# Cross-attention followed by a block-quantised gated feed-forward layer

A Trainium2 kernel in raw Bass, and a series of changes to it. Each change is traced through the code, then its result is given.

The kernel runs three phases, `prepare`, `attend` and `feed_forward`, each with one instruction stream per engine and semaphores as the only order between streams. Most matmul operands are split into a high and a low part: the scalar engine writes the high copy, the vector engine or GpSimd subtracts it to get the low part, and the tensor engine multiplies the pairs into PSUM. `prepare` projects the queries into `q_s`, `attend` walks `UNITS` units of one batch and four heads, projecting keys and values in side banks between the score matmuls, and `feed_forward` steps over `NT` row tiles. Staging buffers such as `qst_hi` and `x2r` are reused once a store semaphore has counted the earlier transfer. PSUM banks are reused once a count from the reading engine has been awaited.

## The inputs

The reference program's inputs, by name, type and shape:

~~~text
x: float32 [8, 224, 512]
ctx_1024: float32 [8, 750, 512]
L0_xattn_wq: float32 [512, 512]
L0_xattn_bq: float32 [512]
L0_xattn_wk: float32 [512, 512]
L0_xattn_bk: float32 [512]
L0_xattn_wv: float32 [512, 512]
L0_xattn_bv: float32 [512]
L0_xattn_wo: float32 [512, 512]
L0_xattn_bo: float32 [512]
L0_ffn_w_gate: float32 [1408, 512]
L0_ffn_w_up: float32 [1408, 512]
L0_ffn_w_down: float32 [512, 1408]
~~~

## The kernel

This version passes the check below. Parts that the changes do not touch are left out, as marked.

~~~python
from contextlib import ExitStack
import concourse.bass as bass
from concourse import mybir
F32 = mybir.dt.float32
F32R = mybir.dt.float32r
ALU = mybir.AluOpType
ACT = mybir.ActivationFunctionType
AX = mybir.AxisListType
P = 128
B, SQ, D = 8, 224, 512
SK = 750
H = 16
DK = D // H
KC = D // P
HG = P // DK
G = H // HG
UNITS = B * G
QT = SQ // 2
KH = 376
K_HALVES = ((0, KH), (KH, SK - KH))
CH = 125
NCH = SK // CH
FF = 1408
FC = FF // P
BLK = 16
NT = B * SQ // P
SLICES = ((0, 512), (512, 512), (1024, 384))
W_ITEMS = 3 * FC
W_BATCH = (W_ITEMS - 1) // B
W_GROUPS = [(2 * (c0 // P) + part * (width // P), 2 * (c0 // P) + (part + 1) * (width // P))
            for c0, width in SLICES for part in range(2)]
GU_GROUPS = len(W_GROUPS)
W_GROUPS += [(2 * FC + n, min(2 * FC + n + 3, 3 * FC)) for n in range(0, FC, 3)]
EARLY_GROUPS, EARLY_ITEMS = 4, 16
EPS = 1e-5
TINY = 1e-12
SCORE_SCALE = float(DK) ** -0.5
STEP = 2.0 ** 22
FLOOR = STEP + 4.0
DOWN = 1.0 - 2.0 ** -23
# ... lines 41 to 52 left out
class Quantiser:
# ... lines 54 to 67 left out
    def scales(self, dve, n, slot, src, width, again=False):
        nb = width // BLK
        s = self.scale[:, slot, 0:nb]
        wait(dve, self.value_ready, n if again else n - 1)
        self.nc.vector.tensor_reduce(self.bmax[:, slot, 0:nb], by_block(src), axis=AX.X, op=ALU.max,
                                     apply_absolute_value=True).then_inc(self.bmax_ready, 1)
# ... lines 74 to 91 left out
    def codes(self, dve, n, width):
# ... lines 93 to 97 left out
        self.nc.vector.scalar_tensor_tensor(out=code, in0=mag, scalar=FLOOR, in1=code, op0=ALU.max,
                                            op1=ALU.subtract).then_inc(self.code_ready, 1)
    def values(self, pool, n, slot, dst, width):
        wait(pool, self.code_ready, n + 1)
        self.nc.gpsimd.tensor_tensor(by_block(dst), by_block(self.code[:, 0:width]),
                                     self.wide(self.scale, slot, width // BLK), ALU.mult
                                     ).then_inc(self.value_ready, 1)
def make_identity(pool, identity, ready):
    pool.memset(identity[:, :], 0.0).then_inc(ready, 1)
    pool.wait_ge(ready, 1)
    pool.affine_select(out=identity[:, :], in_=identity[:, :], compare_op=ALU.not_equal, fill=1.0,
                       base=0, pattern=[[-1, P]], channel_multiplier=1).then_inc(ready, 1)
def prepare(nc, x, wqT, bq, wkT, wvT, w_items, wk_hi, wk_lo, wv_hi, wv_lo, q_s, w_s, kstack, qstack,
            ctxT, ctx_raw):
    with ExitStack() as ctx:
        def sb(name, shape, dt=F32):
            return ctx.enter_context(nc.sbuf_tensor(name, shape, dt))
        def sem(name):
            return ctx.enter_context(nc.semaphore(name))
        X_SLOTS = 3
# ... lines 118 to 128 left out
        t_banks = [ctx.enter_context(nc.psum_tensor(f"t_bank0{i}", [P, 512], F32)) for i in range(2)]
        q_banks = [ctx.enter_context(nc.psum_tensor(f"q_bank{i}", [P, 512], F32)) for i in range(4)]
        w_bank = ctx.enter_context(nc.psum_tensor("w_bank", [P, 512], F32))
# ... lines 132 to 147 left out
        def _(sp):
            xv = x.rearrange("(b t p) d -> b p t d", t=2, p=QT)
            def load_x(b):
                wait(sp, xn_ready, 2 * (b - X_SLOTS + 1))
                sp.dma_start(xt[:, b % X_SLOTS], xv[b]).then_inc(x_loaded[b % X_SLOTS], 16)
            load_x(0)
            for c in range(KC):
                sp.dma_start(wraw[:, 0, c], wqT[c * P:(c + 1) * P, :]).then_inc(wq_loaded[c], 16)
            sp.dma_start(bq_sb[:, :], bq).then_inc(bq_loaded, 16)
            load_x(1)
            load_x(2)
            for k, w in ((1, wkT), (2, wvT)):
                sp.dma_start(wraw[:, k], w.rearrange("(c p) n -> p c n", p=P)).then_inc(w_loaded[k], 16)
            sp.dma_start(wt[:, :], w_items[0]).then_inc(item_loaded, 16)
            sp.dma_start(ctx_raw[:, :, :], ctxT[0].rearrange("(c p) s -> p c s", p=P)
                         ).then_inc(first_ctx_loaded, 16)
            for b in range(B):
                if b + X_SLOTS < B:
                    load_x(b + X_SLOTS)
                for groups in [(0, G)] if b < B - 1 else [(g, g + 1) for g in range(G)]:
                    sp.wait_ge(q_lo_ready, G * b + groups[1])
                    for hl, t in enumerate((qst_hi, qst_lo)):
                        sp.dma_start(q_s[hl, b, groups[0] * P:groups[1] * P].rearrange(
                            "(g p) q -> p g q", p=P), t[:, b % 2, groups[0]:groups[1]].bitcast(F32)
                                     ).then_inc(q_stored[b % 2], 16)
            sp.wait_ge(item_copied, 1)
            sp.dma_start(w_s[0], w_T[:, :, :]).then_inc(item_stored, 16)
            sp.wait_ge(item_stored, 16)
            sp.wait_ge(first_ctx_loaded, 16)
            sp.wait_ge(q_stored[0], 32 * (B // 2))
            sp.wait_ge(q_stored[1], 32 * (B // 2 - 1) + 32 * G)
        @block.gpsimd
        def _(pool):
            make_identity(pool, identity, identity_ready)
            pool.wait_ge(identity_ready, 2)
            pool.memset(kstack[96:P, :, :, :].bitcast(F32), 0.0).then_inc(stack_ready, 1)
            pool.wait_ge(stack_ready, 1)
            pool.memset(qstack[96:P, :, :, :].bitcast(F32), 0.0).then_inc(stack_ready, 1)
            pool.wait_ge(stack_ready, 2)
            pool.memset(kstack[96:98, :, :, :].bitcast(F32), 1.0).then_inc(stack_ready, 1)
            pool.wait_ge(stack_ready, 3)
            quant.ratios(pool, 0, 0, wt[:, :], 512)
            quant.values(pool, 0, 0, wt[:, :], 512)
        @block.scalar
        def _(act):
            def norm(b):
                act.wait_ge(var_ready, b + 1)
                nc.scalar.activation(std[:, :], mv[:, :, 1], ACT.Sqrt).then_inc(std_ready, 1)
            def x_hi(b):
                for t in range(2):
                    act.wait_ge(xT_done, 2 * b + t + 1)
                    nc.scalar.activation(xT_hi[:, b % 2, :, t * QT:(t + 1) * QT],
                                         t_banks[t][:, 0:KC * QT].rearrange("p (c q) -> p c q", c=KC),
                                         ACT.Copy).then_inc(xT_hi_ready, 1)
            def weights_hi(b):
                for n in (2 * b, 2 * b + 1):
                    k, c = divmod(n, KC)
                    act.wait_ge(w_loaded[k + 1], 16)
                    nc.scalar.activation((wk_hi, wv_hi)[k][:, c, :], wraw[:, k + 1, c], ACT.Copy
                                         ).then_inc(w_hi_ready, 1)
            norm(0)
            for c in range(KC):
                act.wait_ge(wq_loaded[c], 16)
                nc.scalar.activation(wq_hi[:, c], wraw[:, 0, c], ACT.Copy).then_inc(wq_hi_ready, 1)
            x_hi(0)
            norm(1)
            act.wait_ge(bq_loaded, 16)
            for b in range(B):
                if b + 2 < B:
                    norm(b + 2)
                if b + 1 < B:
                    x_hi(b + 1)
                for g in range(G):
                    act.wait_ge(q_done, G * b + g + 1)
                    if g == 0:
                        wait(act, q_stored[b % 2], 32 * (b // 2))
                    nc.scalar.activation(qst_hi[:, b % 2, g, :], q_banks[g][:, 0:SQ], ACT.Identity,
                                         bias=bq_sb[:, g:g + 1]).then_inc(q_hi_ready, 1)
                if b < 4:
                    weights_hi(b)
                if b == 3:
                    quant.magnitudes(act, 0, 512)
            act.wait_ge(item_T, 1)
            nc.scalar.activation(w_T[:, :, :], w_bank[:, :].rearrange("p (c q) -> p c q", c=KC), ACT.Copy
                                 ).then_inc(item_copied, 1)
        @block.vector
        def _(dve):
# ... lines 235 to 254 left out
            def x_lo(b):
                for t in range(2):
                    dve.wait_ge(xT_hi_ready, 2 * b + t + 1)
                    s = slice(t * QT, (t + 1) * QT)
                    nc.vector.tensor_tensor(
                        xT_lo[:, b % 2, :, s],
                        t_banks[t][:, 0:KC * QT].rearrange("p (c q) -> p c q", c=KC),
                        xT_hi[:, b % 2, :, s].bitcast(F32), ALU.subtract).then_inc(xT_lo_ready, 1)
            def weights_lo(b):
                for n in (2 * b, 2 * b + 1):
                    k, c = divmod(n, KC)
                    dve.wait_ge(w_hi_ready, n + 1)
                    nc.vector.tensor_tensor((wk_lo, wv_lo)[k][:, c, :], wraw[:, k + 1, c],
                                            (wk_hi, wv_hi)[k][:, c, :].bitcast(F32), ALU.subtract)
            norm(0)
            for c in range(KC):
                dve.wait_ge(wq_hi_ready, c + 1)
                nc.vector.tensor_tensor(wq_lo[:, c], wraw[:, 0, c], wq_hi[:, c].bitcast(F32),
                                        ALU.subtract).then_inc(wq_lo_ready, 1)
            x_lo(0)
            norm(1)
            dve.wait_ge(bq_loaded, 16)
            for b in range(B):
# ... lines 278 to 281 left out
                for g in range(G):
                    dve.wait_ge(q_hi_ready, G * b + g + 1)
                    nc.vector.scalar_tensor_tensor(
                        out=qst_lo[:, b % 2, g, :], in0=q_banks[g][:, 0:SQ], scalar=bq_sb[:, g:g + 1],
                        in1=qst_hi[:, b % 2, g, :].bitcast(F32), op0=ALU.add, op1=ALU.subtract
                    ).then_inc(q_lo_ready, 1)
                if b < 4:
                    weights_lo(b)
                if b == 2:
                    dve.wait_ge(item_loaded, 16)
                    quant.scales(dve, 0, 0, wt[:, :], 512)
                if b == 4:
                    quant.codes(dve, 0, 512)
        @block.tensor
        def _(pe):
            def turn_x(b):
                for t in range(2):
                    pe.wait_ge(xn_ready, 2 * b + t + 1)
                    wait(pe, xT_lo_ready, 2 * b + t - 1)
                    for c in range(KC):
                        last = nc.tensor.transpose(t_banks[t][:, c * QT:(c + 1) * QT],
                                                   xn[:, b % 2, t, c * P:(c + 1) * P],
                                                   identity[0:QT, 0:QT])
                    last.then_inc(xT_done, 1)
            pe.wait_ge(identity_ready, 2)
            turn_x(0)
            for b in range(B):
                if 1 < b + 1 < B:
                    turn_x(b + 1)
                pe.wait_ge(xT_lo_ready, 2 * b + 2)
                if b == 0:
                    pe.wait_ge(wq_lo_ready, KC)
                for g in range(G):
                    wait(pe, q_lo_ready, G * (b - 1) + g + 1)
                    split_products(nc, q_banks[g][:, 0:SQ], [
                        (wq_hi[:, c, g * P:(g + 1) * P], wq_lo[:, c, g * P:(g + 1) * P],
                         xT_hi[:, b % 2, c, :], xT_lo[:, b % 2, c, :]) for c in range(KC)]
                                   ).then_inc(q_done, 1)
                    if b == 0 and g == 1:
                        turn_x(1)
            pe.wait_ge(quant.value_ready, 1)
            for c in range(KC):
                last = nc.tensor.transpose(w_bank[:, c * P:(c + 1) * P], wt[:, c * P:(c + 1) * P],
                                           identity[:, :])
            last.then_inc(item_T, 1)
EARLY = 3
NORM_AT = (3, 4, 4, 4)
def has_early(g, last):
    return not last or g + 2 < G
def unit_plan(g, last):
    pieces = {0: [("K", 0), ("V", 0), ("K", 1), ("V", 1), ("V", 2), ("V", 3), ("V", 4), ("V", 5)],
              1: [("K", 0), ("K", 1), ("T", 0), ("T", 1)],
              2: [("K", 0), ("K", 1), ("T", 2), ("T", 3)],
# ... lines 335 to 342 left out
    for h in range(HG):
        for c in range(NCH // 2):
            if c < 2 - h % 2:
                main += maxima[:1]
                maxima = maxima[1:]
            main.append(("scores", h, c))
            if (h, c) == (HG - 1, 1) and next_unit:
                main.append(("turn",))
        main.append(("head", h))
    assert not maxima
    end = main.index(("turn",)) if next_unit else len(main)
    slots = sum(op[0] in ("max", "scores") for op in main[:end])
    plan, slot = [], 0
    for op in main[:end]:
        plan.append(op)
        if op[0] in ("max", "scores"):
            plan += fills[slot * len(fills) // slots:(slot + 1) * len(fills) // slots]
            slot += 1
    return plan + main[end:], pieces
def attend(nc, ctxT, bk, q_s, w_items, w_s, att_s, wk_hi, wk_lo, wv_hi, wv_lo, kstack, qstack,
           ctx_raw, woT, early_w, wo_raw, wo_loaded, ffw_loaded):
    with ExitStack() as ctx:
        def sb(name, shape, dt=F32):
            return ctx.enter_context(nc.sbuf_tensor(name, shape, dt))
        def sem(name):
            return ctx.enter_context(nc.semaphore(name))
# ... lines 369 to 384 left out
        max_banks = ctx.enter_context(nc.psum_tensor("max_banks", [P, 2, 2, 512], F32))
        score_banks = [ctx.enter_context(nc.psum_tensor(f"score_bank{i}", [P, 512], F32))
                       for i in range(2)]
        max_turned = max_banks[0:4 * HG, 1, 1, KH:KH + QT]
        side_banks = [ctx.enter_context(nc.psum_tensor(f"side_bank{i}", [P, 512], F32))
# ... lines 390 to 407 left out
        K_DMAS, Q_DMAS, M_DMAS = 3 * HG, 3, 2
        AHEAD = 3
        FIRST_PIECES = 2 * AHEAD
# ... lines 411 to 429 left out
        def _(sp):
# ... lines 431 to 438 left out
            def stack_k(g, by_head=None):
                for j in range(HG):
                    for r, part in enumerate((kT_hi, kT_hi, kT_lo)):
                        sp.dma_start(kstack[r * DK:(r + 1) * DK, g, j, :].bitcast(F32),
                                     part[j * DK:(j + 1) * DK, g % 2, :].bitcast(F32)
                                     ).then_inc(by_head[j] if by_head else k_stacked[g], 16)
            def stack_m(g):
                for r in range(2):
# ... lines 447 to 452 left out
            def load_early(g):
                if g == 0:
                    sp.wait_ge(ctx_lo_even, 2 * B)
                    sp.wait_ge(ctx_lo_odd, 2 * B)
                    sp.dma_start(wo_raw, woT.rearrange("(c p) n -> p c n", p=P)
                                 ).then_inc(wo_loaded, 16)
                    sp.wait_ge(k_split, 2 * UNITS)
                    sp.wait_ge(v_ready, NCH * B)
                else:
# ... lines 462 to 473 left out
            for V in range(AHEAD):
                if V == AHEAD - 1:
                    sp.wait_ge(mrow_ready, 1)
                    stack_m(0)
                sp.wait_ge(k_split, 2 * V + 2)
                stack_k(V, first_k_stacked if V == 0 else None)
            def batch(b, last):
# ... lines 481 to 493 left out
                for g in range(G):
# ... lines 495 to 510 left out
                    if not (last and g == G - 1):
                        sp.wait_ge(mrow_ready, v[g]["m"])
                        stack_m((g + 1) % G)
                    if with_k:
                        sp.wait_ge(k_split, v[g]["k"])
                        stack_k(gg)
                    if last:
# ... lines 518 to 524 left out
        def _(pool):
            pool.memset(ones[:, :], 1.0).then_inc(ones_ready, 1)
            pool.wait_ge(ones_ready, 1)
            make_identity(pool, identity, const_ready)
            def split_ctx(b):
                for c in (0, 2):
                    pool.wait_ge(ctx_hi_ready, b * KC + (c + 1))
                    nc.gpsimd.tensor_tensor(ctx_lo[:, c, :], ctx_raw[:, c, :],
                                            ctx_hi[:, c, :].bitcast(F32), ALU.subtract
                                            ).then_inc(ctx_lo_even, 1)
            def half_sums(b, g, h):
                pool.wait_ge(probs_ready, b * 48 + (12 * g + 3 * h + 3))
                nc.gpsimd.tensor_tensor(half_sum[:, h, :], probs[:, h, 0:3 * SQ],
                                        probs[:, h, 3 * SQ:6 * SQ], ALU.add).then_inc(sums_ready, 1)
            pool.wait_ge(const_ready, 2)
            split_ctx(0)
            def batch(b, last):
                for g in range(G):
                    for h in range(HG):
                        k = h - 1 if g == 0 else W_BATCH - 1
                        if k >= 0 and (g == 0 or g == 1 and h == 0):
                            quant.values(pool, b * W_BATCH + k, k % 2, wt[:, k, :], 512)
                        if g == 0:
                            quant.ratios(pool, b * W_BATCH + h, h % 2, wt[:, h, :], 512)
                        if h == 0:
                            wait(pool, pv_done, b * G + g)
                        half_sums(b, g, h)
                    if g == 0 and not last:
                        split_ctx(b + 1)
            batches(pool.Fori, batch)
        @block.scalar
        def _(act):
            def split_ctx(b):
                wait(act, ctx_loaded, b * 16)
                for c in range(KC):
                    nc.scalar.activation(ctx_hi[:, c, :], ctx_raw[:, c, :], ACT.Copy
                                         ).then_inc(ctx_hi_ready, 1)
            def k_hi(g, bank, hh):
                k0, keys = K_HALVES[hh]
                nc.scalar.activation(kT_hi[:, g % 2, k0:k0 + keys], side_banks[bank][:, 0:keys], ACT.Identity,
                                     bias=bk_sb[:, g:g + 1]).then_inc(k_hi_ready, 1)
            def row_of_maxima(V):
                act.wait_ge(mT_done, V + 1)
                nc.scalar.activation(mrow[:, :], max_turned, ACT.Copy
                                     ).then_inc(mrow_ready, 1)
            split_ctx(0)
            act.wait_ge(bk_loaded, 16)
# ... lines 572 to 614 left out
        def _(dve):
# ... lines 616 to 630 left out
            def negate(V):
# ... lines 632 to 639 left out
                nc.vector.scalar_tensor_tensor(out=neg[:, 2 * HG:4 * HG], in0=mx[:, :], scalar=-1.0,
                                               in1=neg_hi[:, :].bitcast(F32), op0=ALU.mult,
                                               op1=ALU.subtract).then_inc(neg_ready, 1)
            def k_lo(g, bank, hh, count):
                dve.wait_ge(k_hi_ready, count)
                k0, keys = K_HALVES[hh]
                nc.vector.scalar_tensor_tensor(out=kT_lo[:, g % 2, k0:k0 + keys],
                                               in0=side_banks[bank][:, 0:keys],
                                               scalar=bk_sb[:, g:g + 1],
                                               in1=kT_hi[:, g % 2, k0:k0 + keys].bitcast(F32),
                                               op0=ALU.add, op1=ALU.subtract).then_inc(k_split, 1)
            def normalise(before, g, b_stored, bank):
                dve.wait_ge(pv_done, before + 1)
                wait(dve, att_ready, before)
                nc.vector.reciprocal(rsum[:, :], side_banks[bank][:, SQ:2 * SQ]).then_inc(rsum_ready, 1)
                dve.wait_ge(rsum_ready, before + 1)
                wait(dve, att_stored[g % 2], b_stored * 32 + 16 * (g // 2))
# ... lines 657 to 663 left out
            V = AHEAD - 1
# ... lines 665 to 713 left out
        def _(pe):
# ... lines 715 to 721 left out
            def early_max_scores(V, g, k_count, q_count, n):
# ... lines 723 to 725 left out
                if n == 1:
                    pe.wait_ge(mrow_ready, V)
                if n < EARLY:
                    max_scores(V, g, *divmod(n, 2))
# ... lines 730 to 737 left out
            def context_ready(b, c):
                pe.wait_ge((ctx_lo_even, ctx_lo_odd)[c % 2], b * 2 + (c // 2 + 1))
            def project_k(g, bank, hh, c):
                k0, keys = K_HALVES[hh]
                return split_products(nc, side_banks[bank][:, 0:keys], [
                    (wk_hi[:, c, g * P:(g + 1) * P], wk_lo[:, c, g * P:(g + 1) * P],
                     ctx_hi[:, c, k0:k0 + keys], ctx_lo[:, c, k0:k0 + keys])],
                    start=c == 0, stop=c == KC - 1)
            def project_v(n, bank, c):
                s = slice(n * CH, (n + 1) * CH)
                return split_products(nc, side_banks[bank][0:CH, :], [
                    (ctx_hi[:, c, s], ctx_lo[:, c, s], wv_hi[:, c, :], wv_lo[:, c, :])],
                    start=c == 0, stop=c == KC - 1)
            def turn_maxima(V):
                pe.wait_ge(neg_ready, V + 1)
                wait(pe, mrow_ready, V)
                nc.tensor.transpose(max_turned, neg[:, :], identity[0:QT, 0:QT]
                                    ).then_inc(mT_done, 1)
            pe.wait_ge(const_ready, 2)
            def first_keys(V, hh, c):
                if c == 0:
                    wait(pe, k_split, 2 * V + hh - 1)
                if V == 0 and hh == 0:
                    context_ready(0, c)
# ... lines 762 to 768 left out
            pe.wait_ge(q_stacked[0], 16 * Q_DMAS)
            for h in range(HG):
                pe.wait_ge(first_k_stacked[h], 16 * K_DMAS // HG)
                for t in range(2):
                    max_scores(0, 0, h, t)
                    first_keys(AHEAD - 1, h // 2, 2 * (h % 2) + t)
            turn_maxima(0)
            for n in range(EARLY):
                early_max_scores(1, 1, k_count(0, 1), 16 * Q_DMAS, n)
            def batch(b, last):
                for g in range(G):
                    plan, pieces = plans[g, last]
                    left = [None, None]
# ... lines 782 to 786 left out
                    for op, *at in plan:
# ... lines 788 to 794 left out
                        elif op == "fill":
                            n, kind, k, quarter = at
                            bank = side(g, n, last)
                            if quarter == 0:
                                wait(pe, *left[bank])
                            if kind == "K":
                                if k == 0 and g == 1:
# ... lines 802 to 814 left out
                            if kind == "T" or quarter == KC - 1:
                                last_mm.then_inc(piece_done, 1)
                        elif op == "turn":
                            turn_maxima(b * G + (g + 1))
                    bank = products_bank(g, last)
                    wait(pe, *left[bank])
                    if g == 0:
                        pe.wait_ge(v_ready, b * NCH + NCH)
                    for c in range(NCH):
# ... lines 824 to 831 left out
                        for h in range(HG):
                            nc.tensor.matmul(side_banks[bank][h * DK:(h + 1) * DK, 0:SQ],
                                             v_sb[:, c, g * P + h * DK:g * P + (h + 1) * DK],
                                             probs[:, h, c * SQ:(c + 1) * SQ],
                                             start=(c == 0), stop=(c == NCH - 1))
                    pe.wait_ge(sums_ready, b * 16 + (4 * g + 4))
                    for c in range(3):
                        for h in range(HG):
                            last_mm = nc.tensor.matmul(side_banks[bank][h * DK:(h + 1) * DK, SQ:2 * SQ],
                                                       ones[:, :], half_sum[:, h, c * SQ:(c + 1) * SQ],
                                                       start=(c == 0), stop=(c == 2))
                    last_mm.then_inc(pv_done, 1)
            batches(pe.Fori, batch)
def feed_forward(nc, x, bo, bv, att_s, w_s, x2_s, out, early_w, raw_buf, wo_raw, wo_loaded, w_loaded):
    with ExitStack() as ctx:
        def sb(name, shape, dt=F32):
            return ctx.enter_context(nc.sbuf_tensor(name, shape, dt))
        def sem(name):
            return ctx.enter_context(nc.semaphore(name))
# ... lines 851 to 864 left out
        gu_banks = ctx.enter_context(nc.psum_tensor("gu_banks", [P, 2, 2, 512], F32))
        o_bank = ctx.enter_context(nc.psum_tensor("o_bank", [P, 512], F32))
        t_banks = [ctx.enter_context(nc.psum_tensor(f"t_bank{i}", [P, 512], F32)) for i in range(2)]
        d_bank = ctx.enter_context(nc.psum_tensor("d_bank", [P, 512], F32))
# ... lines 869 to 881 left out
        d_done, out_ready, out_stored = sem("d_done"), sem("out_ready"), sem("out_stored")
        def lo_items(first, end):
            if end <= EARLY_ITEMS:
                return early_w[:, first:end]
            return late_lo[:, first - EARLY_ITEMS:end - EARLY_ITEMS]
        def number(i):
            return isinstance(i, int)
        def has_o(i):
            return not number(i) or i + 2 < NT
        def has_gu(i):
            return not number(i) or 0 <= i + 1 < NT
        def has_d(i):
            return not number(i) or i >= 0
# ... lines 895 to 918 left out
        def _(sp):
            def load_weights(k):
                first, end = W_GROUPS[k]
                sp.dma_start(lo_items(first, end).bitcast(F32),
                             w_s[first:end].rearrange("n p c q -> p n c q")
                             ).then_inc(w_loaded[k], 16)
            def load_att(rows):
                sp.dma_start(att_lo[:, :, :].bitcast(F32), att_s[:, bass.ds(rows, P)].rearrange(
                    "(c p) q -> p c q", p=P)).then_inc(att_in, 16)
            sp.dma_start(bv_sb[:, :], bv).then_inc(bv_loaded, 16)
            load_att(0)
            sp.dma_start(bo_sb[:, :], bo[None, :].to_broadcast((P, D))).then_inc(bo_loaded, 16)
            sp.dma_start(xb[:, :], x[0:P, :]).then_inc(x_in, 16)
            for k in range(EARLY_GROUPS, GU_GROUPS):
                load_weights(k)
            def step(i, par):
                snap = (lambda v: v) if number(i) else sp.snap
                before_row, row, x2_row, next_row = [snap((i + n) * P) for n in (-1, 0, 2, 3)]
                outs, tiles = snap(i + 0), snap(i + 3)
                out_bytes, x2_rows_stored = snap(i * 16), snap(i * 16 + 16)
                if not number(i) or i > 0:
                    sp.wait_ge(out_ready, outs)
                    sp.dma_start(out[bass.ds(before_row, P), :], x2r[:, :]).then_inc(out_stored, 16)
                if has_next(i):
                    sp.wait_ge(o_done, tiles)
                    load_att(next_row)
                if has_o(i):
                    sp.wait_ge(x2_ready, tiles)
                    sp.dma_start(x2_s[bass.ds(x2_row, P), :], x2[:, :]).then_inc(x2_stored, 16)
                if has_next(i):
                    sp.dma_start(xb[:, :], x[bass.ds(next_row, P), :]).then_inc(x_in, 16)
                if has_d(i):
                    sp.wait_ge(x2_stored, x2_rows_stored)
                    wait(sp, out_stored, out_bytes)
                    sp.dma_start(x2r[:, :], x2_s[bass.ds(row, P), :]).then_inc(x2_in, 16)
                if number(i) and i == -2:
                    for k in range(GU_GROUPS, len(W_GROUPS)):
                        load_weights(k)
            steps(sp.Fori, step)
            sp.wait_ge(out_ready, NT)
            sp.dma_start(out[(NT - 1) * P:NT * P, :], x2r[:, :]).then_inc(out_stored, 16)
            sp.wait_ge(out_stored, 16 * NT)
            sp.wait_ge(x2_stored, 16 * NT)
        @block.gpsimd
        def _(pool):
            make_identity(pool, identity, identity_ready)
            pool.wait_ge(bo_loaded, 16)
            def add_bias(t):
                pool.wait_ge(x_in, t * 16 + 16)
                nc.gpsimd.tensor_tensor(xb[:, :], xb[:, :], bo_sb[:, :], ALU.add
                                        ).then_inc(xb_ready, 1)
            add_bias(0)
            def step(i, par):
                if has_d(i):
                    quant.ratios(pool, h_item(i), 0, hbuf[:, par, :], FF)
                    quant.values(pool, h_item(i), 0, hbuf[:, par, :], FF)
                if has_o(i):
                    quant.ratios(pool, y_item(i), 1, y[:, :], D)
                    quant.values(pool, y_item(i), 1, y[:, :], D)
                if has_next(i):
                    add_bias(i + 3)
            steps(pool.Fori, step)
        @block.scalar
        def _(act):
            act.wait_ge(wo_loaded, 16)
            def output_weights_hi(chunks):
                for c in chunks:
                    nc.scalar.activation(wo_hi[:, c, :], wo_raw[:, c, :], ACT.Copy
                                         ).then_inc(wo_hi_ready, 1)
            output_weights_hi((0, 1))
            act.wait_ge(bv_loaded, 16)
            def attention_hi(t):
                act.wait_ge(att_in, t * 16 + 16)
                for c in range(KC):
                    nc.scalar.activation(att_hi[:, c, :], att_lo[:, c, :].bitcast(F32), ACT.Identity,
                                         bias=bv_sb[:, c:c + 1]).then_inc(att_hi_ready, 1)
            def hi_of(group, bank, dst):
                act.wait_ge(T_done, group + 1)
                n = dst.shape[1]
                nc.scalar.activation(dst, t_banks[bank][:, 0:n * P].rearrange("p (c q) -> p c q", c=n),
                                     ACT.Copy).then_inc(T_hi_ready, 1)
            def h_hi(i, n):
                c0, width = SLICES[n]
                hi_of(h_group(i, n), h_bank(i, n), hT_hi[:, c0 // P:(c0 + width) // P, :])
            def silu(i, n):
# ... lines 1004 to 1006 left out
                nc.scalar.activation(sil[:, n % 2, 0:width], gu_banks[:, n % 2, 0, 0:width], ACT.Silu
                                     ).then_inc(sil_ready, 1)
            def weights_hi(groups):
                for k in groups:
                    act.wait_ge(w_loaded[k], 16)
                    first, end = W_GROUPS[k]
                    nc.scalar.activation(w_hi[:, first:end], lo_items(first, end).bitcast(F32),
                                         ACT.Copy).then_inc(w_hi_ready, 1)
            attention_hi(0)
            output_weights_hi((2, 3))
            weights_hi([0])
            def step(i, par):
                if number(i) and i == 0:
                    weights_hi(range(GU_GROUPS, GU_GROUPS + 2))
                if has_d(i):
                    quant.magnitudes(act, h_item(i), FF)
                if has_o(i):
                    act.wait_ge(var_ready, i + 3)
                    nc.scalar.activation(std[:, :], mv[:, 1:2], ACT.Sqrt).then_inc(std_ready, 1)
                if number(i) and i == -1:
                    weights_hi(range(EARLY_GROUPS, GU_GROUPS))
                if has_gu(i):
                    silu(i, 0)
                if number(i) and i == 0:
                    weights_hi([GU_GROUPS + 2])
                if has_o(i):
                    quant.magnitudes(act, y_item(i), D)
                if has_gu(i):
                    silu(i, 1)
                if number(i) and i == 0:
                    weights_hi(range(GU_GROUPS + 3, len(W_GROUPS)))
                if has_d(i):
                    h_hi(i, 0)
                    h_hi(i, 1)
                if has_gu(i):
                    silu(i, 2)
                if has_d(i):
                    h_hi(i, 2)
                if has_o(i):
                    hi_of(y_group(i), y_bank(i), yT_hi[:, :, :])
                if has_next(i):
                    attention_hi(i + 3)
                if number(i) and i == -2:
                    weights_hi(range(1, EARLY_GROUPS))
            steps(act.Fori, step)
        @block.vector
        def _(dve):
            def output_weights_lo(chunks):
                for c in chunks:
                    dve.wait_ge(wo_hi_ready, c + 1)
                    nc.vector.tensor_tensor(wo_lo[:, c, :], wo_raw[:, c, :], wo_hi[:, c, :].bitcast(F32),
                                            ALU.subtract).then_inc(wo_lo_ready, 1)
            output_weights_lo((0, 1))
            dve.wait_ge(bv_loaded, 16)
            def attention_lo(t):
                for c in range(KC):
                    dve.wait_ge(att_hi_ready, t * KC + (c + 1))
                    nc.vector.scalar_tensor_tensor(
                        out=att_lo[:, c, :], in0=att_lo[:, c, :].bitcast(F32),
                        scalar=bv_sb[:, c:c + 1], in1=att_hi[:, c, :].bitcast(F32),
                        op0=ALU.add, op1=ALU.subtract).then_inc(att_lo_ready, 1)
            def residual(i):
                dve.wait_ge(o_done, i + 3)
# ... lines 1070 to 1083 left out
            def gated(i, par, n):
# ... lines 1085 to 1087 left out
                nc.vector.tensor_tensor(hbuf[:, 1 - par, c0:c0 + width], sil[:, n % 2, 0:width],
                                        gu_banks[:, n % 2, 1, 0:width], ALU.mult
                                        ).then_inc(h_ready, 1)
            def lo_of(group, bank, hi, lo):
                dve.wait_ge(T_hi_ready, group + 1)
                n = lo.shape[1]
                nc.vector.tensor_tensor(lo, t_banks[bank][:, 0:n * P].rearrange("p (c q) -> p c q", c=n),
                                        hi.bitcast(F32), ALU.subtract).then_inc(T_lo_ready, 1)
            def h_lo(i, n):
                c0, width = SLICES[n]
                s = slice(c0 // P, (c0 + width) // P)
                lo_of(h_group(i, n), h_bank(i, n), hT_hi[:, s, :], hT_lo[:, s, :])
            def output(t):
                dve.wait_ge(d_done, t + 1)
                dve.wait_ge(x2_in, t * 16 + 16)
                nc.vector.tensor_tensor(x2r[:, :], d_bank[:, :], x2r[:, :], ALU.add
                                        ).then_inc(out_ready, 1)
            def weights_lo(groups):
                for k in groups:
                    dve.wait_ge(w_hi_ready, k + 1)
                    first, end = W_GROUPS[k]
                    lo = lo_items(first, end)
                    nc.vector.tensor_tensor(lo, lo.bitcast(F32), w_hi[:, first:end].bitcast(F32),
                                            ALU.subtract).then_inc(w_lo_ready, 1)
            attention_lo(0)
            output_weights_lo((2, 3))
            weights_lo([0])
            def step(i, par):
                if has_d(i):
                    dve.wait_ge(h_ready, i * 3 + 3)
                    quant.scales(dve, h_item(i), 0, hbuf[:, par, :], FF,
                                 again=number(i) and i == NT - 1)
                if number(i) and i == 0:
                    weights_lo(range(GU_GROUPS, GU_GROUPS + 2))
                if not number(i) or 0 < i < NT - 1:
                    output(i - 1)
                if has_d(i):
                    quant.codes(dve, h_item(i), FF)
                if number(i) and i == NT - 1:
                    output(i - 1)
                if has_o(i):
                    residual(i)
                    dve.wait_ge(y_ready, i + 3)
                    quant.scales(dve, y_item(i), 1, y[:, :], D, again=number(i) and i == -1)
                if number(i) and i == -1:
                    weights_lo(range(EARLY_GROUPS, GU_GROUPS))
                if has_gu(i):
                    gated(i, par, 0)
                if number(i) and i == 0:
                    weights_lo([GU_GROUPS + 2])
                if has_o(i):
                    quant.codes(dve, y_item(i), D)
                if has_gu(i):
                    gated(i, par, 1)
                if number(i) and i == 0:
                    weights_lo(range(GU_GROUPS + 3, len(W_GROUPS)))
                if has_d(i):
                    h_lo(i, 0)
                    h_lo(i, 1)
                if has_gu(i):
                    gated(i, par, 2)
                if has_d(i):
                    h_lo(i, 2)
                if has_o(i):
                    lo_of(y_group(i), y_bank(i), yT_hi[:, :, :], yT_lo[:, :, :])
                if has_next(i):
                    attention_lo(i + 3)
                if number(i) and i == -2:
                    weights_lo(range(1, EARLY_GROUPS))
# ... lines 1157 to 1159 left out
        def _(pe):
# ... lines 1161 to 1163 left out
            def columns(ap):
                return ap.rearrange("p (n q) -> p n q", q=P)
            def turn(group, bank, item, src, width):
                pe.wait_ge(quant.value_ready, item + 1)
                wait(pe, T_lo_ready, group - 1)
# ... lines 1169 to 1187 left out
            def step(i, par):
                if has_o(i):
                    wait(pe, x2_ready, i + 2)
                    for c in range(KC):
                        if number(i) and i == -2:
                            pe.wait_ge(wo_lo_ready, c + 1)
                        pe.wait_ge(att_lo_ready, (i + 2) * KC + (c + 1))
                        last = split_products(nc, o_bank[:, :], [
                            (att_hi[:, c, :], att_lo[:, c, :], wo_hi[:, c, :], wo_lo[:, c, :])],
                            start=c == 0, stop=c == KC - 1)
                    last.then_inc(o_done, 1)
                if has_gu(i):
                    pe.wait_ge(T_lo_ready, i * 4 + 2 if has_d(i) else i + 2)
                    gate_up(i, 0)
                    gate_up(i, 1)
                if has_d(i):
                    turn_h(i, par, 0)
                    turn_h(i, par, 1)
                if has_gu(i):
                    gate_up(i, 2)
                if has_d(i):
                    turn_h(i, par, 2)
                if has_o(i):
                    turn(y_group(i), y_bank(i), y_item(i), y[:, :], D)
                if has_d(i):
                    wait(pe, out_ready, i)
                    if number(i) and i == 0:
                        pe.wait_ge(w_lo_ready, len(W_GROUPS))
                    for n, (c0, width) in enumerate(SLICES):
                        pe.wait_ge(T_lo_ready, h_group(i, n) + 1)
                        chunks = range(c0 // P, (c0 + width) // P)
                        last = split_products(nc, columns(d_bank[:, :]), [
                            (hT_hi[:, c, :], hT_lo[:, c, :], down_hi[:, c], down_lo[:, c])
                            for c in chunks], start=n == 0, stop=n == len(SLICES) - 1)
                    last.then_inc(d_done, 1)
            steps(pe.Fori, step)
def bass_cross_attention_ffn(nc, x, ctxT, wqT, bq, wkT, bk, wvT, bv, woT, bo, w_items, out):
    with ExitStack() as ctx:
        q_s = nc.dram_tensor("q_s", [2, B, D, SQ], F32, kind="Internal").ap()
        att_s = nc.dram_tensor("att_s", [D, B * SQ], F32, kind="Internal").ap()
        w_s = nc.dram_tensor("w_s", [W_ITEMS, P, KC, P], F32, kind="Internal").ap()
        x2_s = nc.dram_tensor("x2_s", [B * SQ, D], F32, kind="Internal").ap()
        early_w = ctx.enter_context(nc.sbuf_tensor("early_w", [P, EARLY_ITEMS, KC, P], F32R))
        raw_buf = ctx.enter_context(nc.sbuf_tensor("raw_buf", [P, KC * SK], F32))
# ... lines 1232 to 1235 left out
        wo_loaded = ctx.enter_context(nc.semaphore("wo_loaded"))
        ffw_loaded = [ctx.enter_context(nc.semaphore(f"ffw_loaded{i}")) for i in range(len(W_GROUPS))]
        with ExitStack() as kept:
            kstack = kept.enter_context(nc.sbuf_tensor("kstack", [P, G, HG, SK], F32R))
            qstack = kept.enter_context(nc.sbuf_tensor("qstack", [P, G, HG, SQ], F32R))
# ... lines 1241 to 1246 left out
def kernel(**inputs):
# ... lines 1248 to 1267 left out
    for name, a in laid.items():
        arrays[name] = np.ascontiguousarray(a)
        args.append(nc.dram_tensor(name, a.shape, F32, kind="ExternalInput").ap())
    args.append(nc.dram_tensor("out", (B * SQ, D), F32, kind="ExternalOutput").ap())
# ... lines 1272 to 1275 left out
~~~

## The check

Each version is built for the chip and then run in the instruction-level simulator with its race detector on. The run must end, and the outputs must be finite and agree with the reference within bounds. A version can fail by a data race (a PSUM bank conflict among them), a semaphore race, a deadlock, NaN or inf, wrong values, a read of memory that it has not written, or a refusal by the build. The simulator fills memory that was never written with NaN and refuses most reads of bytes that still belong to an earlier tile.

## Change 1, to the kernel above

~~~diff
--- before.py
+++ after.py
@@ -1051,12 +1051,10 @@
             steps(act.Fori, step)
         @block.vector
         def _(dve):
-            def output_weights_lo(chunks):
-                for c in chunks:
-                    dve.wait_ge(wo_hi_ready, c + 1)
-                    nc.vector.tensor_tensor(wo_lo[:, c, :], wo_raw[:, c, :], wo_hi[:, c, :].bitcast(F32),
-                                            ALU.subtract).then_inc(wo_lo_ready, 1)
-            output_weights_lo((0, 1))
+            for c in range(KC):
+                dve.wait_ge(wo_hi_ready, c + 1)
+                nc.vector.tensor_tensor(wo_lo[:, c, :], wo_raw[:, c, :], wo_hi[:, c, :].bitcast(F32),
+                                        ALU.subtract).then_inc(wo_lo_ready, 1)
             dve.wait_ge(bv_loaded, 16)
             def attention_lo(t):
                 for c in range(KC):
@@ -1110,7 +1108,6 @@
                     nc.vector.tensor_tensor(lo, lo.bitcast(F32), w_hi[:, first:end].bitcast(F32),
                                             ALU.subtract).then_inc(w_lo_ready, 1)
             attention_lo(0)
-            output_weights_lo((2, 3))
             weights_lo([0])
             def step(i, par):
                 if has_d(i):
@@ -1119,12 +1116,10 @@
                                  again=number(i) and i == NT - 1)
                 if number(i) and i == 0:
                     weights_lo(range(GU_GROUPS, GU_GROUPS + 2))
-                if not number(i) or 0 < i < NT - 1:
+                if not number(i) or i > 0:
                     output(i - 1)
                 if has_d(i):
                     quant.codes(dve, h_item(i), FF)
-                if number(i) and i == NT - 1:
-                    output(i - 1)
                 if has_o(i):
                     residual(i)
                     dve.wait_ge(y_ready, i + 3)
~~~

The vector engine now splits all four `wo_lo` chunks before `attention_lo(0)`, and in the last step it runs `output(i - 1)` before `quant.codes` instead of after it. Two things are to be checked: whether `wo_hi_ready` can reach `KC` without any work that the vector engine does later, and whether `d_done` and `x2_in` can reach the counts `output(NT - 2)` awaits before `quant.codes(dve, h_item(NT - 1), FF)` runs.

`wo_hi_ready` is raised only by `output_weights_hi` on the scalar engine, twice before `act.wait_ge(bv_loaded, 16)` and twice after `attention_hi(0)`. On that stretch the scalar engine waits for `wo_loaded`, `bv_loaded` and `att_in`, all raised by DMAs. The sync queue issues the `bv` load and `load_att(0)` with no wait before them. `attention_hi(0)` itself awaits nothing of the vector engine, so the count reaches `KC` = 4 while the vector engine stands in its new loop.

`NT` is 14, so `output(12)` in step 13 awaits `d_done` 13 and `x2_in` 208. The tensor engine raises `d_done` to 13 in its step 12, where `wait(pe, out_ready, i)` needs 12, raised by `output(11)`, and the `T_lo_ready` counts come from `h_lo` of step 12. The thirteenth `x2r` load needs `x2_stored` 208, complete with step 10's store, and `out_stored` 192, from the store that follows `out_ready` 12. None of these needs step 13's codes. `output(12)` raises `out_ready` to 13 for the tensor engine's step 13, so no circle forms.

Verdict: it passes the check.

Result: the version passed the check.

## Change 2, on top of change 1

~~~diff
--- before.py
+++ after.py
@@ -164,18 +164,16 @@
             for b in range(B):
                 if b + X_SLOTS < B:
                     load_x(b + X_SLOTS)
-                for groups in [(0, G)] if b < B - 1 else [(g, g + 1) for g in range(G)]:
-                    sp.wait_ge(q_lo_ready, G * b + groups[1])
-                    for hl, t in enumerate((qst_hi, qst_lo)):
-                        sp.dma_start(q_s[hl, b, groups[0] * P:groups[1] * P].rearrange(
-                            "(g p) q -> p g q", p=P), t[:, b % 2, groups[0]:groups[1]].bitcast(F32)
-                                     ).then_inc(q_stored[b % 2], 16)
+                sp.wait_ge(q_lo_ready, G * (b + 1))
+                for hl, t in enumerate((qst_hi, qst_lo)):
+                    sp.dma_start(q_s[hl, b].rearrange("(g p) q -> p g q", p=P),
+                                 t[:, b % 2].bitcast(F32)).then_inc(q_stored[b % 2], 16)
             sp.wait_ge(item_copied, 1)
             sp.dma_start(w_s[0], w_T[:, :, :]).then_inc(item_stored, 16)
             sp.wait_ge(item_stored, 16)
             sp.wait_ge(first_ctx_loaded, 16)
-            sp.wait_ge(q_stored[0], 32 * (B // 2))
-            sp.wait_ge(q_stored[1], 32 * (B // 2 - 1) + 32 * G)
+            for k in range(2):
+                sp.wait_ge(q_stored[k], 16 * B)
         @block.gpsimd
         def _(pool):
             make_identity(pool, identity, identity_ready)
@@ -199,12 +197,9 @@
                     nc.scalar.activation(xT_hi[:, b % 2, :, t * QT:(t + 1) * QT],
                                          t_banks[t][:, 0:KC * QT].rearrange("p (c q) -> p c q", c=KC),
                                          ACT.Copy).then_inc(xT_hi_ready, 1)
-            def weights_hi(b):
-                for n in (2 * b, 2 * b + 1):
-                    k, c = divmod(n, KC)
-                    act.wait_ge(w_loaded[k + 1], 16)
-                    nc.scalar.activation((wk_hi, wv_hi)[k][:, c, :], wraw[:, k + 1, c], ACT.Copy
-                                         ).then_inc(w_hi_ready, 1)
+            def weight_hi(k, hi):
+                act.wait_ge(w_loaded[k], 16)
+                nc.scalar.activation(hi[:, :, :], wraw[:, k], ACT.Copy).then_inc(w_hi_ready, 1)
             norm(0)
             for c in range(KC):
                 act.wait_ge(wq_loaded[c], 16)
@@ -223,8 +218,8 @@
                         wait(act, q_stored[b % 2], 32 * (b // 2))
                     nc.scalar.activation(qst_hi[:, b % 2, g, :], q_banks[g][:, 0:SQ], ACT.Identity,
                                          bias=bq_sb[:, g:g + 1]).then_inc(q_hi_ready, 1)
-                if b < 4:
-                    weights_hi(b)
+                if b < 2:
+                    weight_hi(b + 1, (wk_hi, wv_hi)[b])
                 if b == 3:
                     quant.magnitudes(act, 0, 512)
             act.wait_ge(item_T, 1)
@@ -260,12 +255,9 @@
                         xT_lo[:, b % 2, :, s],
                         t_banks[t][:, 0:KC * QT].rearrange("p (c q) -> p c q", c=KC),
                         xT_hi[:, b % 2, :, s].bitcast(F32), ALU.subtract).then_inc(xT_lo_ready, 1)
-            def weights_lo(b):
-                for n in (2 * b, 2 * b + 1):
-                    k, c = divmod(n, KC)
-                    dve.wait_ge(w_hi_ready, n + 1)
-                    nc.vector.tensor_tensor((wk_lo, wv_lo)[k][:, c, :], wraw[:, k + 1, c],
-                                            (wk_hi, wv_hi)[k][:, c, :].bitcast(F32), ALU.subtract)
+            def weight_lo(k, hi, lo):
+                dve.wait_ge(w_hi_ready, k)
+                nc.vector.tensor_tensor(lo[:, :, :], wraw[:, k], hi[:, :, :].bitcast(F32), ALU.subtract)
             norm(0)
             for c in range(KC):
                 dve.wait_ge(wq_hi_ready, c + 1)
@@ -285,8 +277,8 @@
                         out=qst_lo[:, b % 2, g, :], in0=q_banks[g][:, 0:SQ], scalar=bq_sb[:, g:g + 1],
                         in1=qst_hi[:, b % 2, g, :].bitcast(F32), op0=ALU.add, op1=ALU.subtract
                     ).then_inc(q_lo_ready, 1)
-                if b < 4:
-                    weights_lo(b)
+                if b < 2:
+                    weight_lo(b + 1, (wk_hi, wv_hi)[b], (wk_lo, wv_lo)[b])
                 if b == 2:
                     dve.wait_ge(item_loaded, 16)
                     quant.scales(dve, 0, 0, wt[:, :], 512)
@@ -981,11 +973,8 @@
         @block.scalar
         def _(act):
             act.wait_ge(wo_loaded, 16)
-            def output_weights_hi(chunks):
-                for c in chunks:
-                    nc.scalar.activation(wo_hi[:, c, :], wo_raw[:, c, :], ACT.Copy
-                                         ).then_inc(wo_hi_ready, 1)
-            output_weights_hi((0, 1))
+            for c in range(KC):
+                nc.scalar.activation(wo_hi[:, c, :], wo_raw[:, c, :], ACT.Copy).then_inc(wo_hi_ready, 1)
             act.wait_ge(bv_loaded, 16)
             def attention_hi(t):
                 act.wait_ge(att_in, t * 16 + 16)
@@ -1013,7 +1002,6 @@
                     nc.scalar.activation(w_hi[:, first:end], lo_items(first, end).bitcast(F32),
                                          ACT.Copy).then_inc(w_hi_ready, 1)
             attention_hi(0)
-            output_weights_hi((2, 3))
             weights_hi([0])
             def step(i, par):
                 if number(i) and i == 0:
~~~

The last batch's `q_s` stores, the `wk`/`wv` splits and the high `wo` chunks are issued in fewer, larger or contiguous steps, with semaphore counts rewritten to match. Two things are to be checked: whether each `weight_lo` waits for a `w_hi_ready` count that covers the `weight_hi` whose result it reads, and whether each `q_stored` semaphore totals exactly `16 * B` once all stores have landed.

`weight_hi` runs on the scalar engine for `b` = 0 and 1 with `k` = 1 and 2, each adding one to `w_hi_ready` after writing all of `wk_hi`, then all of `wv_hi`. `weight_lo` runs for the same `b`, pairs the same tensors and waits for `w_hi_ready` of `k`: 1 covers `wk_hi`, 2 covers `wv_hi`. `weight_hi` waits only for `w_loaded[k]`, raised by a DMA, so the scalar engine cannot be held there by the vector engine.

Each batch issues two stores of 16 on `q_stored[b % 2]`. `B` is 8, so each semaphore gets four batches, 4 * 32 = 128 = `16 * B`. The stores follow `q_lo_ready` of `G * (b + 1)`, so all four groups of both tensors are written. Before batch `b` refills a slot, the scalar engine awaits `32 * (b // 2)`, every increment issued on that semaphore so far, so no later transfer can fill in the count.

The four `wo_hi` chunks need only `wo_loaded`, and the vector engine awaits them in order by `c + 1`.

Verdict: it passes the check.

Result: the version passed the check.

## Change 3, on top of change 2

~~~diff
--- before.py
+++ after.py
@@ -317,7 +317,7 @@
                                            identity[:, :])
             last.then_inc(item_T, 1)
 EARLY = 3
-NORM_AT = (3, 4, 4, 4)
+NORM_AT = (4, 4, 4, 4)
 def has_early(g, last):
     return not last or g + 2 < G
 def unit_plan(g, last):
@@ -342,7 +342,7 @@
                 main.append(("turn",))
         main.append(("head", h))
     assert not maxima
-    end = main.index(("turn",)) if next_unit else len(main)
+    end = len(main)
     slots = sum(op[0] in ("max", "scores") for op in main[:end])
     plan, slot = [], 0
     for op in main[:end]:
@@ -742,8 +742,7 @@
                     start=c == 0, stop=c == KC - 1)
             def turn_maxima(V):
                 pe.wait_ge(neg_ready, V + 1)
-                wait(pe, mrow_ready, V)
-                nc.tensor.transpose(max_turned, neg[:, :], identity[0:QT, 0:QT]
+                nc.tensor.transpose(side_banks[0][0:4 * HG, 0:QT], neg[:, :], identity[0:QT, 0:QT]
                                     ).then_inc(mT_done, 1)
             pe.wait_ge(const_ready, 2)
             def first_keys(V, hh, c):
@@ -764,6 +763,7 @@
                 for t in range(2):
                     max_scores(0, 0, h, t)
                     first_keys(AHEAD - 1, h // 2, 2 * (h % 2) + t)
+            pe.wait_ge(k_split, FIRST_PIECES - 1)
             turn_maxima(0)
             for n in range(EARLY):
                 early_max_scores(1, 1, k_count(0, 1), 16 * Q_DMAS, n)
~~~

Fills are spread over the whole unit, the first `NORM_AT` entry becomes 4, and `turn_maxima` transposes into `side_banks[0]` without its `mrow_ready` wait, with a `k_split` wait before the first call. Two things are to be checked: whether `row_of_maxima` reads the region that this transpose writes, and whether `side_banks[0]` holds no unread or unfinished piece at every `turn_maxima`.

`max_turned` is `max_banks[0:4 * HG, 1, 1, KH:KH + QT]`, columns 376 to 487 of the fourth bank. `row_of_maxima` still copies it after `mT_done` reaches `V + 1`, but that count is now raised by a transpose into `side_banks[0][0:4 * HG, 0:QT]`. The wait passes and nothing has written the region. It starts at column `KH`, where the wider key half of 376 ends, and in `prepare` the fourth bank was `q_bank1`, written only in `0:SQ`, 224 columns. The copy for `V` = 0 reads PSUM that was never written.

The new wait asks for `k_split` 5, five of the six first pieces, before `turn_maxima(0)`. Inside `batch`, `turn_maxima` awaits only `neg_ready`, while fills now lie on both sides of the turn, K and V pieces in `KC` quarters. No printed wait keeps the transpose off a partial sum in `side_banks[0]`.

That second fault is met later. `early_max_scores(1, ...)` at `n == 1` awaits `mrow_ready` 1, so the first `row_of_maxima` must run before the tensor engine enters `batch`.

Verdict: it reads memory that it has not written, or goes out of bounds.

Result: the version read memory that it had not written, or went out of bounds.

~~~text
RuntimeError: Attempt to read data for psum tensor max_banks (id: 8) accessed memory that's uninitialized
~~~
